# A change to a kernel

A Trainium2 kernel in raw Bass. Each change is traced through the code before it is run; then its result is given, and at the end why.

## The inputs

The reference program's inputs, by name, type and shape:

~~~text
L0_attn_x: float32 [32, 256, 128]
L0_attn_Wq: float32 [128, 128]
L0_attn_bq: float32 [128]
L0_attn_Wk: float32 [128, 128]
L0_attn_bk: float32 [128]
L0_attn_Wv: float32 [128, 128]
L0_attn_bv: float32 [128]
L0_attn_Wo: float32 [128, 128]
L0_attn_bo: float32 [128]
L0_ffn_w1_w: float32 [512, 128]
L0_ffn_w1_s: float32 [512]
L0_ffn_w2_w: float32 [512, 128]
L0_ffn_w2_s: float32 [512]
L0_ffn_h1_w: float32 [512, 512]
L0_ffn_h1_s: float32 [512]
L0_ffn_h2_w: float32 [512, 512]
L0_ffn_h2_s: float32 [512]
L0_ffn_w3_w: float32 [128, 512]
L0_ffn_w3_s: float32 [128]
~~~

## The kernel

This version passes the check below. Parts that the changes do not touch are left out, as marked.

~~~python
from contextlib import ExitStack
import numpy as np
import concourse.bass as bass
from concourse import mybir
F32 = mybir.dt.float32
F32R = mybir.dt.float32r
BF16 = mybir.dt.bfloat16
I32 = mybir.dt.int32
ALU = mybir.AluOpType
ACT = mybir.ActivationFunctionType
AX_X = mybir.AxisListType.X
P = 128
B, T, D = 32, 256, 128
H, HD = 16, 8
FF = 512
KT = FF // P
PAIRS = B // 2
TOK = 2 * T
TT = TOK // P
U, C = 4, 4
BIG = -(2.0 ** 100)
EPS = 1e-5
ROW_DATA, ROW_MAX, ROWS = 4, 28, 30
Q_PARTS, K_PARTS = "hlh", "hhl"
AFTER_S = {
    0: [("gu", 0), ("pv", 1, 3)], 1: [("gu", 1), ("araw", 1), ("ghi", 0)], 2: [("gu", 2), ("atr", 1), ("anorm", 1), ("ghi", 1)],
    3: [("gu", 3), ("ghi", 2)], 4: [("atT", 1), ("ghi", 3), ("table", "gelu")],
    5: [("wo",), ("h", 1, 0)], 6: [("h", 1, 1), ("qx",)], 7: [("h", 1, 2), ("qq",)],
    8: [("h", 1, 3)], 9: [("mT", 0), ("qhi",), ("qstack",)], 10: [("h", 2, 0), ("zt", 1), ("lnstat", 1), ("rstd", 1)],
    11: [("h", 2, 1)], 12: [("lnnorm", 1), ("h", 2, 2)], 13: [("h", 2, 3)], 14: [("qk",), ("table", "exp")],
}
AFTER_ST = {
    0: [("w3",)], 1: [("mT", 1), ("res2",)], 2: [("khi",), ("kstack",), ("qv",)], 4: [("zt", 2), ("lnstat", 2)], 5: [("rstd", 2)],
    6: [("x1t",)], 7: [("lnnorm", 2)], 8: [("xload",), ("x1split",)], 11: [("araw", 0)], 13: [("atr", 0), ("anorm", 0)],
    15: [("atT", 0), ("table", "silu")],
}
HP = H // 2
def make_schedule():
    steps = []
# ... lines 40 to 55 left out
SCHEDULE = make_schedule()
STAGE_L = [("pv", 1, 3), ("araw", 1), ("atr", 1), ("anorm", 1), ("atT", 1),
           ("wo",), ("zt", 1), ("lnstat", 1), ("rstd", 1), ("lnnorm", 1), ("x1t",), ("x1split",)]
PAIR_OF_STAGE = {"Q": 1, "A": 0, "L": -1, "F": -2, "X": 2, "T": 0}
def stage_of(s):
    if s in STAGE_L:
        return "L"
    if s[0] in ("qx", "qq", "qhi", "qstack", "qk", "khi", "kstack", "qv"):
        return "Q"
    if s[0] in ("gu", "ghi", "h", "w3", "res2", "zt", "lnstat", "rstd", "lnnorm"):
        return "F"
    return {"xload": "X", "table": "T"}.get(s[0], "A")
F_UNITS = [(n, m) for m in range(KT) for n in ("g", "u")] + [
    ("h", i, m) for i in (1, 2) for m in range(KT)] + [("w3",), ("zt", 2)]
F_BY_ACT = [u for u in F_UNITS if u[0] in "gh"]
ONE_KINDS = ("qx", "qq", "qk", "qv", "mT", "atr", "atT", "wo", "zt", "x1t")
TABLES = [s for s in SCHEDULE if s[0] == "table"]
ONE_UNITS = [s for s in SCHEDULE if s[0] in ONE_KINDS and s != ("zt", 2)]
def build_layer(nc, x, wq, wk, wv, wo, vecs, bv, w1, w2, h1, h2, w3, qrows, krows, out):
    ctx = ExitStack()
    with ctx:
        def sb(name, shape, dt=F32):
            return ctx.enter_context(nc.sbuf_tensor(name, shape, dt))
        def sem(name):
            return ctx.enter_context(nc.semaphore(name))
        class Signal:
            def __init__(self, name, per, unit=1):
                self.sem, self.per, self.unit = sem(name), per, unit
            def wait(self, eng, pair, k=None):
                v = (pair * self.per + (self.per if k is None else k)) * self.unit
                if isinstance(v, int) and v <= 0:
                    return
                eng.wait_ge(self.sem, v)
        wq_sb, wk_sb = sb("wq_sb", [P, D]), sb("wk_sb", [P, D])
        wv_sb, wo_sb = sb("wv_sb", [P, D]), sb("wo_sb", [P, D])
        vec_sb = sb("vec_sb", [P, 4 + 4 * KT])
        bq_scaled = sb("bq_scaled", [P, 1])
        bv_sb = sb("bv_sb", [P, D])
        ident = sb("ident", [P, P])
        ident_bf = sb("ident_bf", [P, P], BF16)
        mask2 = sb("mask2", [P, 2, P], BF16)
        neg_half = sb("neg_half", [P, TT])
        ones_col = sb("ones_col", [P, 1])
        SPLIT = (("w1", FF), ("w2", FF), ("h1", KT * FF), ("h2", KT * FF), ("w3", KT * D))
        w_hi = {n: sb(n + "_hi", [P, c], F32R) for n, c in SPLIT}
        w_lo = {n: sb(n + "_lo", [P, c], F32R) for n, c in SPLIT}
        lo_max = sb("lo_max", [P, sum(c for _, c in SPLIT) // FF])
        lo_all = sb("lo_all", [P, 1])
        lo_flag = sb("lo_flag", [1, 1])
        table_in, table_out = sb("table_in", [1, 1]), sb("table_out", [1, 1])
        x_tok = sb("x_tok", [P, TT, D])
        xT = [sb(f"xT{i}", [P, TOK]) for i in range(2)]
        qk32 = [sb("q32", [P, TOK]), sb("k32", [P, TOK])]
        qk_hi = [sb("q_hi", [P, TOK], F32R), sb("k_hi", [P, TOK], F32R)]
        qk_lo = [sb("q_lo", [P, TOK], F32R), sb("k_lo", [P, TOK], F32R)]
        qs = [sb(f"qs{i}", [P, U, TOK], F32R) for i in range(2)]
        ks = [sb(f"ks{i}", [P, U, TOK], F32R) for i in range(2)]
        vst = [sb(f"vst{i}", [P, TT, U, C, 32]) for i in range(2)]
        mx3 = sb("mx3", [P, C, U, 3])
        m32 = sb("m32", [P, 2, C, U])
        mhl = sb("mhl", [P, 2, C, 2, U])
        mT_sb = sb("mT_sb", [32, T], F32R)
# ... lines 118 to 127 left out
        rstd = [sb(f"rstd{i}", [P, TT]) for i in (1, 2)]
# ... lines 129 to 131 left out
        sg = sb("sg", [P, 2, TOK])
# ... lines 133 to 136 left out
        ps = ctx.enter_context(nc.psum_tensor("ps", [P, 8, TOK], F32))
        SCORE, FB, PVB, ONE = ((0, 1), (2, 3)), (4, 5), 6, 7
        LN_BANK = (ONE, FB[1])
        proj_in = sem("proj_in")
        rows_in = sem("rows_in")
        ffn_in = sem("ffn_in")
        bq_ready = sem("bq_ready")
        pool_const, vst_zero = sem("pool_const"), sem("vst_zero")
        rows_done = sem("rows_done")
        split_hi, split_lo, split_mx = sem("split_hi"), sem("split_lo"), sem("split_mx")
        lo_summed, lo_product, flag_ready = sem("lo_summed"), sem("lo_product"), sem("flag_ready")
        x_loaded = Signal("x_loaded", 1, 16)
        q_full = Signal("q_full", 4)
        xT_ready = Signal("xT_ready", 1)
        qk32_ready = Signal("qk32_ready", 2)
        qkhi_ready = Signal("qkhi_ready", 2)
        qklo_ready = Signal("qklo_ready", 2)
        v_ready = Signal("v_ready", 2)
        stacked = Signal("stacked", 24, 16)
        s_full = Signal("s_full", 2 * HP)
        s_free = Signal("s_free", 2 * HP)
        m_step = Signal("m_step", 8)
        mT_full = Signal("mT_full", 2)
        mT_ready = Signal("mT_ready", 2)
        m_sent = Signal("m_sent", 8, 16)
        t_full = Signal("t_full", 2 * HP)
        t_free = Signal("t_free", 2 * HP)
        masked = Signal("masked", 2 * HP)
        pv_done = Signal("pv_done", 8)
        raw_ready = Signal("raw_ready", 2)
        at_full = Signal("at_full", 4)
# ... lines 168 to 184 left out
        x1lo_ready = Signal("x1lo_ready", 1)
        h0hi_ready = Signal("h0hi_ready", KT)
        hhi_ready = Signal("hhi_ready", 2 * KT)
        hlo_ready = Signal("hlo_ready", 3 * KT)
        stored = Signal("stored", 1, 16)
        table_touched = Signal("table_touched", len(TABLES))
        one_read = {("qx",): (xT_ready, 1), ("qq",): (qk32_ready, 1), ("qk",): (qk32_ready, 2),
                    ("qv",): (v_ready, 2), ("mT", 0): (mT_ready, 1), ("mT", 1): (mT_ready, 2),
                    ("atr", 0): (rT_ready, 1), ("atr", 1): (rT_ready, 2),
                    ("atT", 0): (attT_ready, 1), ("atT", 1): (attT_ready, 2),
                    ("wo",): (zT_ready[0], 1), ("x1t",): (x1T_ready, 1), ("zt", 1): (ln_part[0], TT)}
        def wait_one(eng, s, t, stages, before):
            uses = [(v, t - 1) for v in ONE_UNITS if stage_of(v) in before]
            uses += [(v, t) for v in ONE_UNITS[:ONE_UNITS.index(s)] if stage_of(v) in stages]
            if uses:
                v, of = uses[-1]
                signal, k = one_read[v]
                signal.wait(eng, of + PAIR_OF_STAGE[stage_of(v)], k)
        def wait_score_banks(eng, n, pair):
            if n < 2:
                t_free.wait(eng, pair - 1, n - 2 + 2 * HP + 1)
            elif n < 2 * HP + 2:
                s_free.wait(eng, pair, n - 1)
            else:
                t_free.wait(eng, pair, n - 2 * HP - 1)
        def wait_f_bank(eng, unit, pair):
# ... lines 211 to 214 left out
            if last in F_BY_ACT:
                f_act.wait(eng, pair, F_BY_ACT.index(last) + 1)
            elif last == ("w3",):
                zT_ready[1].wait(eng, pair)
# ... lines 219 to 222 left out
        def first_slot(slot):
            slot(-1, 1, "QX", "")
        def later_slots(eng, slot):
            full = "ALQFX"
            slot(0, 0, "AQX", "QX")
            slot(1, 1, "ALQX", "AQX")
            slot(2, 0, full, "ALQX")
            slot(3, 1, full, full)
            with eng.Fori(0, (PAIRS - 6) // 2) as i:
                slot(2 * i + 4, 0, full, full)
                slot(2 * i + 5, 1, full, full)
            slot(PAIRS - 2, 0, "ALQF", full)
            slot(PAIRS - 1, 1, "ALF", "ALQF")
            slot(PAIRS, 0, "LF", "ALF")
            slot(PAIRS + 1, 1, "F", "LF")
        def steps(t, par, stages):
            for s in SCHEDULE:
                stage = stage_of(s)
                if stage in stages or stage == "T":
                    d = PAIR_OF_STAGE[stage]
                    yield s, t + d, (par + d) % 2
# ... lines 244 to 249 left out
        def carry(eng, name):
            eng.sem_inc(steps_passed[name], 1)
        block = ctx.enter_context(nc.Block())
        @block.sync
        def _(sp):
            def load_x(q):
                sp.dma_start(x_tok[:], x[q]).then_inc(x_loaded.sem, 16)
            load_x(0)
            for dst, src in ((wq_sb, wq), (vec_sb, vecs), (wk_sb, wk), (wv_sb, wv)):
                sp.dma_start(dst[:], src).then_inc(proj_in, 16)
            sp.dma_start(bv_sb[:], bv.broadcast_to([P, D])).then_inc(proj_in, 16)
            for i, src in enumerate((qrows, krows)):
                sp.dma_start(sg[:, i, :], src).then_inc(rows_in, 16)
            sp.dma_start(wo_sb[:], wo).then_inc(ffn_in, 16)
            src = {"w1": w1, "w2": w2, "h1": h1, "h2": h2, "w3": w3}
            for name, cols, buf in staged:
                sp.dma_start(buf, src[name][:, cols]).then_inc(ffn_in, 16)
            sp.wait_ge(rows_done, ROWS_DONE)
            def slot(t, par, stages, before):
                for s, q, p in steps(t, par, stages):
                    kind = s[0]
                    if kind == "xload":
                        q_full.wait(sp, q - 1, 1)
                        carry(sp, "sp")
                        load_x(q)
                    elif kind in ("qstack", "kstack"):
                        w = ("qstack", "kstack").index(kind)
                        stack = (qs, ks)[w][p]
                        t_full.wait(sp, q - 2)
                        carry(sp, "sp")
                        qklo_ready.wait(sp, q, w + 1)
                        carry(sp, "sp")
                        for part, letter in enumerate((Q_PARTS, K_PARTS)[w]):
                            src = (qk_hi if letter == "h" else qk_lo)[w]
                            for c in range(C):
                                r = 32 * c + ROW_DATA + HD * part
                                sp.dma_start(stack[r:r + HD, :, :].bitcast(F32),
                                             src[32 * c:32 * c + 32, :].bitcast(F32)
                                             ).then_inc(stacked.sem, 16)
                    elif kind == "mT":
                        b = s[1]
                        mT_ready.wait(sp, q, b + 1)
                        carry(sp, "sp")
                        for c in range(C):
                            r = 32 * c + ROW_MAX
                            sp.dma_start(qs[p][r:r + 2, :, b * T:(b + 1) * T].bitcast(F32),
                                         mT_sb[8 * c:8 * c + 8, :].bitcast(F32)).then_inc(m_sent.sem, 16)
                    elif kind == "lnnorm" and s[1] == 2:
                        ln_part[1].wait(sp, q)
                        carry(sp, "sp")
                        sp.dma_start(out[q], o_tok[:]).then_inc(stored.sem, 16)
            first_slot(slot)
            later_slots(sp, slot)
            stored.wait(sp, PAIRS - 1)
        @block.tensor
        def _(pe):
            def slot_program(split_weights):
# ... lines 307 to 319 left out
                def slot(t, par, stages, before):
                    for s, q, p in steps(t, par, stages):
# ... lines 322 to 329 left out
                        elif kind in ("qq", "qk"):
                            w = ("qq", "qk").index(kind)
                            xT_ready.wait(pe, q)
                            pe.matmul(ps[:, ONE, :], (wq_sb, wk_sb)[w][:], xT[p][:],
                                      start=True, stop=True).then_inc(q_full.sem, 1)
# ... lines 335 to 339 left out
                        elif kind == "s":
                            _, b, n = s
                            u, banks = n // 2, SCORE[n % 2]
                            if (b, n) == (0, 0):
                                stacked.wait(pe, q)
                            wait_score_banks(pe, HP * b + n, q)
                            for e, bank in enumerate(banks):
                                c = 2 * (n % 2) + e
                                qr = qs[p][32 * c:32 * c + ROW_MAX, u, b * T:(b + 1) * T]
                                kr = ks[p][32 * c:32 * c + ROW_MAX, u, b * T:(b + 1) * T]
                                pe.matmul(ps[:, bank, 0:T], qr[:, P:T], kr, start=True, stop=False,
                                          skip_group_check=True)
                                pe.matmul(ps[:, bank, T:T + P], qr[:, 0:P], kr[:, 0:P], start=False,
                                          stop=False, skip_group_check=True)
                                last = pe.matmul(ps[:, bank, P:T + P], ident_bf[:],
                                                 mask2[:].rearrange("p a k -> p (a k)"),
                                                 start=False, stop=True, skip_group_check=True)
                            last.then_inc(s_full.sem, 1)
                        elif kind == "mT":
                            b = s[1]
                            m_step.wait(pe, q, 4 * b + 4)
                            for it in range(2):
                                last = pe.transpose(ps[0:32, ONE, it * P:(it + 1) * P],
                                                    mhl[:, it].rearrange("p c a u -> p (c a u)"), ident[:])
                            last.then_inc(mT_full.sem, 1)
                        elif kind == "st":
                            _, b, n = s
                            u, banks = n // 2, SCORE[n % 2]
                            if n == 0:
                                m_sent.wait(pe, q, 4 * b + 4)
                            wait_score_banks(pe, 2 * HP + HP * b + n, q)
                            for e, bank in enumerate(banks):
                                c = 2 * (n % 2) + e
                                qr = qs[p][32 * c:32 * c + ROWS, u, b * T:(b + 1) * T]
                                kr = ks[p][32 * c:32 * c + ROWS, u, b * T:(b + 1) * T]
                                pe.matmul(ps[:, bank, 0:P], kr[:, P:T], qr[:, P:T], start=True, stop=False,
                                          skip_group_check=True)
                                last = pe.matmul(ps[:, bank, P:P + T], kr[:, 0:P], qr, start=False,
                                                 stop=True, skip_group_check=True)
                            last.then_inc(t_full.sem, 1)
                        elif kind == "pv":
                            _, b, u = s
                            half, odd = u // 2, u % 2
# ... lines 383 to 437 left out
                            def wait_hi(k):
                                if m == 0 and layer == 1:
                                    h0hi_ready.wait(pe, q, k + 1)
                                elif m == 0:
                                    hhi_ready.wait(pe, q, k + 1)
                            def wait_lo(k):
                                if m == 0:
                                    hlo_ready.wait(pe, q, KT * (layer - 1) + k + 1)
# ... lines 446 to 449 left out
                        elif kind == "w3":
                            wait_f_bank(pe, s, q)
                            ff_group(ps[:, FB[0], :], "w3", [k * D for k in range(KT)],
                                     lambda k: h_hi[0][:, k, :], lambda k: h_lo[0][:, k, :],
                                     lambda k: hhi_ready.wait(pe, q, KT + k + 1),
                                     lambda k: hlo_ready.wait(pe, q, 2 * KT + k + 1)
                                     ).then_inc(e_full.sem, 1)
                return slot
            pe.wait_ge(pool_const, POOL_CONSTS)
            pe.wait_ge(proj_in, 16 * PROJ_LOADS)
            first_slot(slot_program(split_weights=False))
            pe.wait_ge(lo_summed, 1)
            v_ready.wait(pe, 0)
            pe.matmul(ps[0:1, ONE, 0:1], lo_all[:], ones_col[:], start=True, stop=True).then_inc(lo_product, 1)
            pe.wait_ge(flag_ready, 1)
            flag = pe.value_load(lo_flag[0:1, 0:1].bitcast(I32))
            with pe.If(flag == 0):
                later_slots(pe, slot_program(split_weights=False))
            with pe.Else():
                later_slots(pe, slot_program(split_weights=True))
        @block.scalar
        def _(act):
            act.wait_ge(proj_in, 16 * PROJ_LOADS)
            nc.scalar.mul(bq_scaled[:], vec_sb[:, 0:1], float(HD) ** -0.5).then_inc(bq_ready, 1)
            act.wait_ge(bq_ready, 1)
            act.wait_ge(pool_const, POOL_CONSTS)
            def slot(t, par, stages, before):
                for s, q, p in steps(t, par, stages):
                    kind = s[0]
                    if kind == "qx":
                        q_full.wait(act, q, 1)
                        zT_ready[0].wait(act, q - 2)
                        nc.scalar.copy(xT[p][:], ps[:, ONE, :]).then_inc(xT_ready.sem, 1)
                    elif kind in ("qq", "qk"):
                        w = ("qq", "qk").index(kind)
                        q_full.wait(act, q, 2 + w)
                        qklo_ready.wait(act, q - 1, w + 1)
                        bias = vec_sb[:, 1:2] if w else bq_scaled[:]
                        nc.scalar.activation(qk32[w][:], ps[:, ONE, :], ACT.Identity, bias=bias,
                                             scale=1.0 if w else float(HD) ** -0.5
                                             ).then_inc(qk32_ready.sem, 1)
                    elif kind == "st":
                        _, b, n = s
                        u, c = n // 2, 2 * (n % 2)
                        first, last = SCORE[n % 2]
                        t_full.wait(act, q, HP * b + n + 1)
                        if c == 0:
                            pv_done.wait(act, q, U * (b - 1) + u + 1)
                        nc.scalar.activation(pt[u][:, c:c + 2, :], ps[:, first:last + 1, 0:3 * P],
                                             ACT.Exp).then_inc(t_free.sem, 1)
                    elif s == ("araw", 1):
                        pv_done.wait(act, q)
                        at_full.wait(act, q, 1)
                        nc.scalar.copy(raw[:], ps[:, PVB, :]).then_inc(raw_ready.sem, 1)
                    elif kind == "table":
                        table_touched.wait(act, t + 1, TABLES.index(s))
                        nc.scalar.activation(table_out[:], table_in[:],
                                             {"silu": ACT.Silu, "gelu": ACT.Gelu, "exp": ACT.Exp}[s[1]]
                                             ).then_inc(table_touched.sem, 1)
                    elif kind == "atr":
                        b = s[1]
                        at_full.wait(act, q, 2 * b + 1)
                        attn_ready.wait(act, q, 4 * b)
                        nc.scalar.copy(rT[:].rearrange("p a k -> p (a k)"), ps[:, ONE, :]
                                       ).then_inc(rT_ready.sem, 1)
                    elif kind == "atT":
                        b = s[1]
                        at_full.wait(act, q, 2 * b + 2)
                        if b == 0:
                            l_full.wait(act, q - 1, 1)
                        nc.scalar.copy(attT[:, b * T:(b + 1) * T], ps[:, ONE, 0:T]
                                       ).then_inc(attT_ready.sem, 1)
                    elif kind == "x1t":
                        l_full.wait(act, q)
                        zT_ready[1].wait(act, q - 2)
                        x1lo_ready.wait(act, q - 2)
                        nc.scalar.copy(x1T[p][:], ps[:, ONE, :]).then_inc(x1T_ready.sem, 1)
                    elif kind == "gu":
                        m = s[1]
                        unit = ("g", m)
                        f_full.wait(act, q, F_UNITS.index(unit) + 1)
                        f_dve.wait(act, q, m - 1)
                        nc.scalar.activation(sg[:, m % 2, :], ps[:, FB[unit[0] == "u"], :], ACT.Silu,
                                             scale=vec_sb[:, 4 + m:5 + m]).then_inc(f_act.sem, 1)
                    elif kind == "ghi":
                        m = s[1]
                        f_dve.wait(act, q, m + 1)
                        if m == 0:
                            e_full.wait(act, q - 1, 1)
                        nc.scalar.copy(h_hi[0][:, m, :], hf[:, m % 4, :]).then_inc(h0hi_ready.sem, 1)
                    elif kind == "h":
                        _, layer, m = s
                        n = layer * KT + m
                        f_full.wait(act, q, F_UNITS.index(s) + 1)
                        hlo_ready.wait(act, q, n - 3)
                        col = 4 + (1 + layer) * KT + m
                        nc.scalar.activation(hf[:, n % 4, :], ps[:, FB[m % 2], :], ACT.Gelu,
                                             scale=vec_sb[:, col:col + 1]).then_inc(f_act.sem, 1)
                        if (layer, m) == (1, 0):
                            f_full.wait(act, q - 1)
                        f_act.wait(act, q, n + 1)
                        nc.scalar.copy(h_hi[layer % 2][:, m, :], hf[:, n % 4, :]).then_inc(hhi_ready.sem, 1)
            first_slot(slot)
            act.wait_ge(ffn_in, 16 * (1 + len(staged)))
            for name, cols, buf in staged:
                nc.scalar.copy(w_hi[name][:, cols], buf).then_inc(split_hi, 1)
            later_slots(act, slot)
        @block.vector
        def _(dve):
            dve.wait_ge(rows_in, 32)
            for i in range(2):
                for w, stack in enumerate((qs[i], ks[i])):
                    for u in range(U):
                        nc.vector.tensor_copy(stack[:, u, :], sg[:, w, :]).then_inc(rows_done, 1)
            dve.wait_ge(vst_zero, 2)
            for i in range(2):
                for odd in range(2):
                    for j in range(TT):
                        nc.vector.memset(vst[i][:, j, odd::2, :, 16 * odd + HD:16 * odd + HD + 1],
                                         1.0).then_inc(rows_done, 1)
            dve.wait_ge(rows_done, ROWS_DONE)
            dve.wait_ge(proj_in, 16 * PROJ_LOADS)
            dve.wait_ge(pool_const, POOL_CONSTS)
            def slot(t, par, stages, before):
                for s, q, p in steps(t, par, stages):
                    kind = s[0]
                    if kind in ("qhi", "khi"):
                        w = ("qhi", "khi").index(kind)
                        qk32_ready.wait(dve, q, w + 1)
                        stacked.wait(dve, q - 1)
                        nc.vector.tensor_copy(qk_hi[w][:], qk32[w][:]).then_inc(qkhi_ready.sem, 1)
                        qkhi_ready.wait(dve, q, w + 1)
                        nc.vector.tensor_tensor(qk_lo[w][:], qk32[w][:], qk_hi[w][:].bitcast(F32),
                                                ALU.subtract).then_inc(qklo_ready.sem, 1)
                    elif kind == "qv":
                        q_full.wait(dve, q, 4)
                        pv_done.wait(dve, q - 2)
                        pv = ps[:, ONE, :].rearrange("p (j v e c d) -> p j v e c d", j=TT, v=2, e=2, c=C)
                        bb = bv_sb[:].rearrange("p (j v e c d) -> p j v e c d", j=1, v=2, e=2, c=C)
                        vv = vst[p][:].rearrange("p j (v e) c d -> p j v e c d", e=2)
                        for odd in range(2):
                            nc.vector.tensor_tensor(
                                vv[:, :, :, odd, :, 16 * odd:16 * odd + HD],
                                pv[:, :, :, odd],
                                bb[:, :, :, odd].broadcast_to([P, TT, 2, C, HD]),
                                ALU.add).then_inc(v_ready.sem, 1)
                    elif kind == "s":
                        _, b, n = s
# ... lines 598 to 606 left out
                    elif kind == "max":
                        b = s[1]
                        s_free.wait(dve, q, HP * (b + 1))
                        nc.vector.tensor_tensor(m32[:, 1], mx3[:, :, :, 0], mx3[:, :, :, 1],
                                                ALU.max).then_inc(m_step.sem, 1)
                        nc.vector.tensor_copy(m32[:, 0], mx3[:, :, :, 2]).then_inc(m_step.sem, 1)
                        m_step.wait(dve, q, 4 * b + 2)
                        mT_full.wait(dve, q, b)
                        nc.vector.tensor_scalar(mhl[:, :, :, 0].bitcast(F32R), m32[:], -1.0, None,
                                                ALU.mult).then_inc(m_step.sem, 1)
                        m_step.wait(dve, q, 4 * b + 3)
                        for it in range(2):
                            last = nc.vector.scalar_tensor_tensor(
                                out=mhl[:, it, :, 1], in0=m32[:, it], scalar=-1.0,
                                in1=mhl[:, it, :, 0], op0=ALU.mult, op1=ALU.subtract)
                        last.then_inc(m_step.sem, 1)
                    elif kind == "mT":
                        b = s[1]
                        mT_full.wait(dve, q, b + 1)
                        m_sent.wait(dve, q, 4 * b)
                        nc.vector.tensor_copy(mT_sb[:], ps[0:32, ONE, 0:T]).then_inc(mT_ready.sem, 1)
                    elif s == ("araw", 0):
                        pv_done.wait(dve, q, 4)
                        at_full.wait(dve, q - 1, 3)
                        nc.vector.tensor_copy(raw[:], ps[:, PVB, :]).then_inc(raw_ready.sem, 1)
                    elif kind == "anorm":
                        b = s[1]
                        rT_ready.wait(dve, q, b + 1)
                        rv = rT[:].rearrange("p a (c e k) -> p a c e k", c=C, e=2)
                        nc.vector.reciprocal(rec[:], rv[:, :, :, :, HD]).then_inc(rec_ready.sem, 1)
                        rec_ready.wait(dve, q, b + 1)
                        at_full.wait(dve, q, 2 * b)
                        for half in range(2):
                            for it in range(2):
# ... lines 641 to 643 left out
                                nc.vector.tensor_tensor(
                                    o, rv[:, a, :, :, 0:HD],
                                    rec[:, a].unsqueeze(3).broadcast_to([P, C, 2, HD]),
                                    ALU.mult).then_inc(attn_ready.sem, 1)
                    elif kind == "wo":
                        l_full.wait(dve, q, 1)
                        l_full.wait(dve, q - 1, 2)
                        nc.vector.scalar_tensor_tensor(
                            out=zT[0][:], in0=ps[:, ONE, :], scalar=vec_sb[:, 2:3],
                            in1=xT[p][:], op0=ALU.add, op1=ALU.add).then_inc(zT_ready[0].sem, 1)
                    elif kind == "lnstat":
                        n = s[1] - 1
# ... lines 656 to 660 left out
                        for j in range(TT):
                            if j == 0:
                                ln_stats[n].wait(dve, q)
                                carry(dve, "dve")
                            nc.vector.bn_aggr(mv[n][:, j, :], st6[n][:, j, :]).then_inc(ln_mv[n].sem, 1)
                    elif kind == "lnnorm":
                        n = s[1] - 1
# ... lines 668 to 673 left out
                        for j in range(TT):
                            nc.vector.tensor_scalar(
                                dst[:, j, :], ps[:, LN_BANK[n], j * P:(j + 1) * P], mv[n][:, j, 0:1],
                                rstd[n][:, j:j + 1], ALU.subtract, ALU.mult).then_inc(ln_part[n].sem, 1)
                    elif kind == "x1split":
                        x1T_ready.wait(dve, q)
                        f_full.wait(dve, q - 1, 2 * KT)
                        nc.vector.tensor_copy(x1hi[:], x1T[p][:]).then_inc(x1hi_ready.sem, 1)
                        x1hi_ready.wait(dve, q)
                        nc.vector.tensor_tensor(x1lo[:], x1T[p][:], x1hi[:].bitcast(F32),
                                                ALU.subtract).then_inc(x1lo_ready.sem, 1)
                    elif kind == "gu":
                        m = s[1]
                        unit = ("u", m)
                        f_full.wait(dve, q, F_UNITS.index(unit) + 1)
                        f_act.wait(dve, q, F_BY_ACT.index(("g", m)) + 1)
                        hlo_ready.wait(dve, q, m - 3)
                        nc.vector.scalar_tensor_tensor(
                            out=hf[:, m % 4, :], in0=ps[:, FB[unit[0] == "u"], :],
                            scalar=vec_sb[:, 4 + KT + m:5 + KT + m], in1=sg[:, m % 2, :],
                            op0=ALU.mult, op1=ALU.mult).then_inc(f_dve.sem, 1)
                    elif kind == "res2":
                        e_full.wait(dve, q, 1)
                        e_full.wait(dve, q - 1, 2)
                        nc.vector.scalar_tensor_tensor(
                            out=zT[1][:], in0=ps[:, FB[0], :], scalar=vec_sb[:, 3:4],
                            in1=x1T[p][:], op0=ALU.mult, op1=ALU.add).then_inc(zT_ready[1].sem, 1)
            first_slot(slot)
            dve.wait_ge(ffn_in, 16 * (1 + len(staged)))
            for n, (name, cols, buf) in enumerate(staged):
                dve.wait_ge(split_hi, n + 1)
                nc.vector.tensor_tensor(w_lo[name][:, cols], buf, w_hi[name][:, cols].bitcast(F32),
                                        ALU.subtract).then_inc(split_lo, 1)
                dve.wait_ge(split_lo, n + 1)
                nc.vector.tensor_reduce(lo_max[:, n:n + 1], w_lo[name][:, cols].bitcast(F32), AX_X, ALU.max,
                                        apply_absolute_value=True).then_inc(split_mx, 1)
            dve.wait_ge(split_mx, len(staged))
            nc.vector.tensor_reduce(lo_all[:], lo_max[:], AX_X, ALU.max).then_inc(lo_summed, 1)
            dve.wait_ge(lo_product, 1)
            nc.vector.tensor_copy(lo_flag[:], ps[0:1, ONE, 0:1]).then_inc(flag_ready, 1)
            later_slots(dve, slot)
        @block.gpsimd
        def _(pool):
            nc.gpsimd.memset(ident[:], 0.0).then_inc(pool_const, 1)
            nc.gpsimd.memset(ident_bf[:], 0.0).then_inc(pool_const, 1)
            nc.gpsimd.memset(mask2[:], 0.0).then_inc(pool_const, 1)
            nc.gpsimd.memset(neg_half[:], -0.5).then_inc(pool_const, 1)
            nc.gpsimd.memset(ones_col[:], 1.0).then_inc(pool_const, 1)
            nc.gpsimd.memset(table_in[:], 0.0).then_inc(pool_const, 1)
            pool.wait_ge(pool_const, 6)
            for m in (ident, ident_bf):
                nc.gpsimd.affine_select(out=m[:], in_=m[:], compare_op=ALU.not_equal, fill=1.0, base=0,
                                        pattern=[[-1, P]], channel_multiplier=1).then_inc(pool_const, 1)
            nc.gpsimd.affine_select(out=mask2[:], in_=mask2[:], compare_op=ALU.is_ge, fill=BIG, base=0,
                                    pattern=[[0, 2], [-1, P]], channel_multiplier=1).then_inc(pool_const, 1)
            for i in range(2):
                nc.gpsimd.memset(vst[i][:], 0.0).then_inc(vst_zero, 1)
            def slot(t, par, stages, before):
                for s, q, p in steps(t, par, stages):
                    kind = s[0]
                    if kind == "sel":
                        _, b, n = s
                        u, c = n // 2, 2 * (n % 2)
                        t_free.wait(pool, q, HP * b + n + 1)
                        carry(pool, "pool")
                        diag = pt[u][:, c:c + 2, 0:2 * P]
                        nc.gpsimd.affine_select(out=diag, in_=diag, compare_op=ALU.is_ge, fill=0.0, base=0,
                                                pattern=[[0, 2], [0, 2], [1, P]],
                                                channel_multiplier=-1).then_inc(masked.sem, 1)
                    elif kind == "rstd":
                        n = s[1] - 1
                        ln_mv[n].wait(pool, q)
                        carry(pool, "pool")
                        nc.gpsimd.tensor_scalar(ve[n][:], mv[n][:, :, 1], EPS, None, ALU.add
                                                ).then_inc(ln_ve[n].sem, 1)
                        ln_ve[n].wait(pool, q)
                        nc.gpsimd.tensor_tensor(rstd[n][:], ve[n][:], neg_half[:], ALU.pow
                                                ).then_inc(ln_rstd[n].sem, 1)
                    elif kind in ("gu", "h"):
                        layer, m = (0, s[1]) if kind == "gu" else (s[1], s[2])
                        n = layer * KT + m
                        if layer:
                            hhi_ready.wait(pool, q, n - KT + 1)
                        else:
                            h0hi_ready.wait(pool, q, m + 1)
                        nc.gpsimd.tensor_tensor(h_lo[layer % 2][:, m, :], hf[:, n % 4, :],
                                                h_hi[layer % 2][:, m, :].bitcast(F32),
                                                ALU.subtract).then_inc(hlo_ready.sem, 1)
            first_slot(slot)
            later_slots(pool, slot)
PROJ_LOADS = 5
POOL_CONSTS = 9
ROWS_DONE = 4 * U + 4 * TT
def stack_rows():
    pos = np.tile(np.arange(T), 2).astype(np.float32)
    q = np.zeros((C, 32, TOK), np.float32)
    k = np.zeros((C, 32, TOK), np.float32)
    q[:, 0], k[:, 0] = 1.0, pos
    q[:, 1], k[:, 1] = -pos, 1.0
    for row, edge in ((2, 64), (3, 192)):
        q[:, row], k[:, row] = np.where(pos < edge, BIG, 0.0), (pos >= edge)
    k[:, ROW_MAX:ROW_MAX + 2] = 1.0
    return q.reshape(P, TOK), k.reshape(P, TOK)
def kernel(**inputs):
    import concourse.bacc as _bacc
    from concourse import mybir as _mybir
    from concourse.bass_utils import run_bass_kernel_spmd as _run
    a = {k: np.asarray(v) for k, v in inputs.items()}
    order = np.arange(D).reshape(U, C, HD).transpose(1, 2, 0).reshape(-1)
    def tiles(w):
        o, i = w.shape
        return w.T.reshape(i // P, P, o).transpose(1, 0, 2).reshape(P, -1)
    vecs = np.concatenate(
        [a["L0_attn_bq"][order].reshape(P, 1), a["L0_attn_bk"][order].reshape(P, 1),
         a["L0_attn_bo"].reshape(P, 1), a["L0_ffn_w3_s"].reshape(P, 1)]
        + [a[n].reshape(KT, P).T for n in ("L0_ffn_w1_s", "L0_ffn_w2_s", "L0_ffn_h1_s", "L0_ffn_h2_s")], axis=1)
    qrows, krows = stack_rows()
    arrays = {
        "x": a["L0_attn_x"].reshape(PAIRS, TT, P, D).transpose(0, 2, 1, 3),
        "wq": a["L0_attn_Wq"][order].T, "wk": a["L0_attn_Wk"][order].T,
        "wv": a["L0_attn_Wv"].T, "wo": a["L0_attn_Wo"].T,
        "vecs": vecs, "bv": a["L0_attn_bv"].reshape(1, D),
        "w1": tiles(a["L0_ffn_w1_w"]), "w2": tiles(a["L0_ffn_w2_w"]),
        "h1": tiles(a["L0_ffn_h1_w"]), "h2": tiles(a["L0_ffn_h2_w"]), "w3": tiles(a["L0_ffn_w3_w"]),
        "qrows": qrows, "krows": krows,
    }
    nc = _bacc.Bacc("TRN2", target_bir_lowering=False, num_devices=1)
    feed, args = {}, []
    for name, v in arrays.items():
        feed[f"in_{name}"] = np.ascontiguousarray(v)
        args.append(nc.dram_tensor(f"in_{name}", v.shape, _mybir.dt.from_np(v.dtype), kind="ExternalInput").ap())
    out = nc.dram_tensor("out_0", (PAIRS, P, TT, D), F32, kind="ExternalOutput").ap()
    build_layer(nc, *args, out)
    r = _run(nc, [feed], core_ids=[0])
    got = np.asarray(r.results[0]["out_0"])
    return got.reshape(PAIRS, P, TT, D).transpose(0, 2, 1, 3).reshape(B, T, D)
~~~

## The check

Each version is built for the chip and then run in the instruction-level simulator with its race detector on. The run must end, and the outputs must be finite and agree with the reference within bounds. A version can fail by a data race, a semaphore race, a deadlock, NaN or inf, wrong values, a read of memory that it has not written, or a refusal by the build. The simulator fills memory that was never written with NaN and refuses most reads of bytes that still belong to an earlier tile.

## Change 1, to the kernel above

~~~diff
--- before.py
+++ after.py
@@ -20,17 +20,18 @@
 U, C = 4, 4
 BIG = -(2.0 ** 100)
 EPS = 1e-5
-ROW_DATA, ROW_MAX, ROWS = 4, 28, 30
 Q_PARTS, K_PARTS = "hlh", "hhl"
+MAX_FIRST, MAX_STEP = 15, 16
 AFTER_S = {
-    0: [("gu", 0), ("pv", 1, 3)], 1: [("gu", 1), ("araw", 1), ("ghi", 0)], 2: [("gu", 2), ("atr", 1), ("anorm", 1), ("ghi", 1)],
-    3: [("gu", 3), ("ghi", 2)], 4: [("atT", 1), ("ghi", 3), ("table", "gelu")],
-    5: [("wo",), ("h", 1, 0)], 6: [("h", 1, 1), ("qx",)], 7: [("h", 1, 2), ("qq",)],
-    8: [("h", 1, 3)], 9: [("mT", 0), ("qhi",), ("qstack",)], 10: [("h", 2, 0), ("zt", 1), ("lnstat", 1), ("rstd", 1)],
-    11: [("h", 2, 1)], 12: [("lnnorm", 1), ("h", 2, 2)], 13: [("h", 2, 3)], 14: [("qk",), ("table", "exp")],
+    0: [("gu", 0), ("pv", 1, 3), ("qx",)], 1: [("gu", 1), ("araw", 1), ("ghi", 0), ("qq",)],
+    2: [("gu", 2), ("atr", 1), ("anorm", 1), ("ghi", 1)],
+    3: [("gu", 3), ("ghi", 2), ("qk",)], 4: [("atT", 1), ("ghi", 3), ("table", "gelu")],
+    5: [("wo",), ("h", 1, 0), ("qstack",)], 6: [("h", 1, 1), ("kstack",)], 7: [("h", 1, 2), ("qv",)],
+    8: [("h", 1, 3)], 9: [("mT", 0)], 10: [("h", 2, 0), ("zt", 1), ("lnstat", 1), ("rstd", 1)],
+    11: [("h", 2, 1)], 12: [("lnnorm", 1), ("h", 2, 2)], 13: [("h", 2, 3)], 14: [("table", "exp")],
 }
 AFTER_ST = {
-    0: [("w3",)], 1: [("mT", 1), ("res2",)], 2: [("khi",), ("kstack",), ("qv",)], 4: [("zt", 2), ("lnstat", 2)], 5: [("rstd", 2)],
+    0: [("w3",)], 1: [("mT", 1), ("res2",)], 4: [("zt", 2), ("lnstat", 2)], 5: [("rstd", 2)],
     6: [("x1t",)], 7: [("lnnorm", 2)], 8: [("xload",), ("x1split",)], 11: [("araw", 0)], 13: [("atr", 0), ("anorm", 0)],
     15: [("atT", 0), ("table", "silu")],
 }
@@ -60,7 +61,7 @@
 def stage_of(s):
     if s in STAGE_L:
         return "L"
-    if s[0] in ("qx", "qq", "qhi", "qstack", "qk", "khi", "kstack", "qv"):
+    if s[0] in ("qx", "qq", "qstack", "qk", "kstack", "qv"):
         return "Q"
     if s[0] in ("gu", "ghi", "h", "w3", "res2", "zt", "lnstat", "rstd", "lnnorm"):
         return "F"
@@ -91,6 +92,7 @@
         vec_sb = sb("vec_sb", [P, 4 + 4 * KT])
         bq_scaled = sb("bq_scaled", [P, 1])
         bv_sb = sb("bv_sb", [P, D])
+        qk_bias = [bq_scaled[:], vec_sb[:, 1:2]]
         ident = sb("ident", [P, P])
         ident_bf = sb("ident_bf", [P, P], BF16)
         mask2 = sb("mask2", [P, 2, P], BF16)
@@ -103,9 +105,9 @@
         lo_all = sb("lo_all", [P, 1])
         lo_flag = sb("lo_flag", [1, 1])
         table_in, table_out = sb("table_in", [1, 1]), sb("table_out", [1, 1])
+        no_max = sb("no_max", [32, TOK], F32R)
         x_tok = sb("x_tok", [P, TT, D])
         xT = [sb(f"xT{i}", [P, TOK]) for i in range(2)]
-        qk32 = [sb("q32", [P, TOK]), sb("k32", [P, TOK])]
         qk_hi = [sb("q_hi", [P, TOK], F32R), sb("k_hi", [P, TOK], F32R)]
         qk_lo = [sb("q_lo", [P, TOK], F32R), sb("k_lo", [P, TOK], F32R)]
         qs = [sb(f"qs{i}", [P, U, TOK], F32R) for i in range(2)]
@@ -148,17 +150,16 @@
         x_loaded = Signal("x_loaded", 1, 16)
         q_full = Signal("q_full", 4)
         xT_ready = Signal("xT_ready", 1)
-        qk32_ready = Signal("qk32_ready", 2)
         qkhi_ready = Signal("qkhi_ready", 2)
         qklo_ready = Signal("qklo_ready", 2)
         v_ready = Signal("v_ready", 2)
-        stacked = Signal("stacked", 24, 16)
+        stacked = Signal("stacked", 7, 16)
         s_full = Signal("s_full", 2 * HP)
         s_free = Signal("s_free", 2 * HP)
         m_step = Signal("m_step", 8)
         mT_full = Signal("mT_full", 2)
         mT_ready = Signal("mT_ready", 2)
-        m_sent = Signal("m_sent", 8, 16)
+        m_sent = Signal("m_sent", 2, 16)
         t_full = Signal("t_full", 2 * HP)
         t_free = Signal("t_free", 2 * HP)
         masked = Signal("masked", 2 * HP)
@@ -188,7 +189,7 @@
         hlo_ready = Signal("hlo_ready", 3 * KT)
         stored = Signal("stored", 1, 16)
         table_touched = Signal("table_touched", len(TABLES))
-        one_read = {("qx",): (xT_ready, 1), ("qq",): (qk32_ready, 1), ("qk",): (qk32_ready, 2),
+        one_read = {("qx",): (xT_ready, 1), ("qq",): (qklo_ready, 1), ("qk",): (qklo_ready, 2),
                     ("qv",): (v_ready, 2), ("mT", 0): (mT_ready, 1), ("mT", 1): (mT_ready, 2),
                     ("atr", 0): (rT_ready, 1), ("atr", 1): (rT_ready, 2),
                     ("atT", 0): (attT_ready, 1), ("atT", 1): (attT_ready, 2),
@@ -281,19 +282,17 @@
                         carry(sp, "sp")
                         for part, letter in enumerate((Q_PARTS, K_PARTS)[w]):
                             src = (qk_hi if letter == "h" else qk_lo)[w]
-                            for c in range(C):
-                                r = 32 * c + ROW_DATA + HD * part
-                                sp.dma_start(stack[r:r + HD, :, :].bitcast(F32),
-                                             src[32 * c:32 * c + 32, :].bitcast(F32)
-                                             ).then_inc(stacked.sem, 16)
+                            sp.dma_start(stack[part::4, :, :].bitcast(F32),
+                                         src[:].bitcast(F32)).then_inc(stacked.sem, 16)
+                        if w == 0:
+                            sp.dma_start(stack[MAX_FIRST::MAX_STEP, :, :].bitcast(F32),
+                                         no_max[:].bitcast(F32)).then_inc(stacked.sem, 16)
                     elif kind == "mT":
                         b = s[1]
                         mT_ready.wait(sp, q, b + 1)
                         carry(sp, "sp")
-                        for c in range(C):
-                            r = 32 * c + ROW_MAX
-                            sp.dma_start(qs[p][r:r + 2, :, b * T:(b + 1) * T].bitcast(F32),
-                                         mT_sb[8 * c:8 * c + 8, :].bitcast(F32)).then_inc(m_sent.sem, 16)
+                        sp.dma_start(qs[p][MAX_FIRST::MAX_STEP, :, b * T:(b + 1) * T].bitcast(F32),
+                                     mT_sb[:].bitcast(F32)).then_inc(m_sent.sem, 16)
                     elif kind == "lnnorm" and s[1] == 2:
                         ln_part[1].wait(sp, q)
                         carry(sp, "sp")
@@ -345,8 +344,8 @@
                             wait_score_banks(pe, HP * b + n, q)
                             for e, bank in enumerate(banks):
                                 c = 2 * (n % 2) + e
-                                qr = qs[p][32 * c:32 * c + ROW_MAX, u, b * T:(b + 1) * T]
-                                kr = ks[p][32 * c:32 * c + ROW_MAX, u, b * T:(b + 1) * T]
+                                qr = qs[p][32 * c:32 * c + 32, u, b * T:(b + 1) * T]
+                                kr = ks[p][32 * c:32 * c + 32, u, b * T:(b + 1) * T]
                                 pe.matmul(ps[:, bank, 0:T], qr[:, P:T], kr, start=True, stop=False,
                                           skip_group_check=True)
                                 pe.matmul(ps[:, bank, T:T + P], qr[:, 0:P], kr[:, 0:P], start=False,
@@ -366,12 +365,12 @@
                             _, b, n = s
                             u, banks = n // 2, SCORE[n % 2]
                             if n == 0:
-                                m_sent.wait(pe, q, 4 * b + 4)
+                                m_sent.wait(pe, q, b + 1)
                             wait_score_banks(pe, 2 * HP + HP * b + n, q)
                             for e, bank in enumerate(banks):
                                 c = 2 * (n % 2) + e
-                                qr = qs[p][32 * c:32 * c + ROWS, u, b * T:(b + 1) * T]
-                                kr = ks[p][32 * c:32 * c + ROWS, u, b * T:(b + 1) * T]
+                                qr = qs[p][32 * c:32 * c + 32, u, b * T:(b + 1) * T]
+                                kr = ks[p][32 * c:32 * c + 32, u, b * T:(b + 1) * T]
                                 pe.matmul(ps[:, bank, 0:P], kr[:, P:T], qr[:, P:T], start=True, stop=False,
                                           skip_group_check=True)
                                 last = pe.matmul(ps[:, bank, P:P + T], kr[:, 0:P], qr, start=False,
@@ -457,6 +456,7 @@
                 return slot
             pe.wait_ge(pool_const, POOL_CONSTS)
             pe.wait_ge(proj_in, 16 * PROJ_LOADS)
+            pe.wait_ge(bq_ready, 2)
             first_slot(slot_program(split_weights=False))
             pe.wait_ge(lo_summed, 1)
             v_ready.wait(pe, 0)
@@ -471,7 +471,8 @@
         def _(act):
             act.wait_ge(proj_in, 16 * PROJ_LOADS)
             nc.scalar.mul(bq_scaled[:], vec_sb[:, 0:1], float(HD) ** -0.5).then_inc(bq_ready, 1)
-            act.wait_ge(bq_ready, 1)
+            nc.scalar.mul(wq_sb[:], wq_sb[:], float(HD) ** -0.5).then_inc(bq_ready, 1)
+            act.wait_ge(bq_ready, 2)
             act.wait_ge(pool_const, POOL_CONSTS)
             def slot(t, par, stages, before):
                 for s, q, p in steps(t, par, stages):
@@ -483,11 +484,9 @@
                     elif kind in ("qq", "qk"):
                         w = ("qq", "qk").index(kind)
                         q_full.wait(act, q, 2 + w)
-                        qklo_ready.wait(act, q - 1, w + 1)
-                        bias = vec_sb[:, 1:2] if w else bq_scaled[:]
-                        nc.scalar.activation(qk32[w][:], ps[:, ONE, :], ACT.Identity, bias=bias,
-                                             scale=1.0 if w else float(HD) ** -0.5
-                                             ).then_inc(qk32_ready.sem, 1)
+                        stacked.wait(act, q - 1)
+                        nc.scalar.activation(qk_hi[w][:], ps[:, ONE, :], ACT.Identity, bias=qk_bias[w]
+                                             ).then_inc(qkhi_ready.sem, 1)
                     elif kind == "st":
                         _, b, n = s
                         u, c = n // 2, 2 * (n % 2)
@@ -557,6 +556,7 @@
         @block.vector
         def _(dve):
             dve.wait_ge(rows_in, 32)
+            nc.vector.tensor_scalar(no_max[:], sg[0:32, 0, :], 0.0, None, ALU.mult).then_inc(rows_done, 1)
             for i in range(2):
                 for w, stack in enumerate((qs[i], ks[i])):
                     for u in range(U):
@@ -573,14 +573,13 @@
             def slot(t, par, stages, before):
                 for s, q, p in steps(t, par, stages):
                     kind = s[0]
-                    if kind in ("qhi", "khi"):
-                        w = ("qhi", "khi").index(kind)
-                        qk32_ready.wait(dve, q, w + 1)
-                        stacked.wait(dve, q - 1)
-                        nc.vector.tensor_copy(qk_hi[w][:], qk32[w][:]).then_inc(qkhi_ready.sem, 1)
+                    if kind in ("qq", "qk"):
+                        w = ("qq", "qk").index(kind)
                         qkhi_ready.wait(dve, q, w + 1)
-                        nc.vector.tensor_tensor(qk_lo[w][:], qk32[w][:], qk_hi[w][:].bitcast(F32),
-                                                ALU.subtract).then_inc(qklo_ready.sem, 1)
+                        nc.vector.scalar_tensor_tensor(
+                            out=qk_lo[w][:], in0=ps[:, ONE, :], scalar=qk_bias[w],
+                            in1=qk_hi[w][:].bitcast(F32), op0=ALU.add, op1=ALU.subtract
+                            ).then_inc(qklo_ready.sem, 1)
                     elif kind == "qv":
                         q_full.wait(dve, q, 4)
                         pv_done.wait(dve, q - 2)
@@ -623,7 +622,7 @@
                     elif kind == "mT":
                         b = s[1]
                         mT_full.wait(dve, q, b + 1)
-                        m_sent.wait(dve, q, 4 * b)
+                        m_sent.wait(dve, q, b)
                         nc.vector.tensor_copy(mT_sb[:], ps[0:32, ONE, 0:T]).then_inc(mT_ready.sem, 1)
                     elif s == ("araw", 0):
                         pv_done.wait(dve, q, 4)
@@ -763,16 +762,16 @@
             later_slots(pool, slot)
 PROJ_LOADS = 5
 POOL_CONSTS = 9
-ROWS_DONE = 4 * U + 4 * TT
+ROWS_DONE = 1 + 4 * U + 4 * TT
 def stack_rows():
     pos = np.tile(np.arange(T), 2).astype(np.float32)
     q = np.zeros((C, 32, TOK), np.float32)
     k = np.zeros((C, 32, TOK), np.float32)
-    q[:, 0], k[:, 0] = 1.0, pos
-    q[:, 1], k[:, 1] = -pos, 1.0
-    for row, edge in ((2, 64), (3, 192)):
+    q[:, 3], k[:, 3] = 1.0, pos
+    q[:, 7], k[:, 7] = -pos, 1.0
+    for row, edge in ((11, 64), (19, 192)):
         q[:, row], k[:, row] = np.where(pos < edge, BIG, 0.0), (pos >= edge)
-    k[:, ROW_MAX:ROW_MAX + 2] = 1.0
+    k[:, MAX_FIRST::MAX_STEP] = 1.0
     return q.reshape(P, TOK), k.reshape(P, TOK)
 def kernel(**inputs):
     import concourse.bacc as _bacc
~~~

### Trace

1. Hunks in order, without judgement.
- Constants: `ROW_*` go; `MAX_FIRST, MAX_STEP = 15, 16` arrive.
- `AFTER_S`/`AFTER_ST`: `qx` moves from S6 to S0, `qq` S7 to S1, `qk` S14 to S3, `qstack` S9 to S5, `kstack` ST2 to S6, `qv` ST2 to S7. `qhi` and `khi` go.
- `stage_of` drops those two kinds.
- `qk_bias` is a list of two APs. `no_max` [32, 512] F32R is added; `q32`, `k32` go.
- Signals: `qk32_ready` goes, `stacked` per 24 to 7, `m_sent` per 8 to 2. `one_read` for `qq`, `qk` uses `qklo_ready`.
- SP: strided-partition DMAs into `qs`/`ks`, plus a `no_max` DMA and one `mT` DMA.
- PE: score operands take 32 rows; the `m_sent` count changes and a `bq_ready` wait is added.
- ACT: `wq_sb` scaled in place; `qk_hi` written directly from bank ONE.
- DVE: `no_max` produced; `qk_lo` formed from bank ONE; `m_sent` count.
- Host: `ROWS_DONE` and row positions.

2. Does the new row layout agree everywhere? `order` puts partition 32c + 4d + u. `stack[part::4, :, :]` has 32 rows × 4 u × 512, matched with `src[:]` of 128 × 512: source partition 4r + u goes to row 4r + part, u. With r = 8c + d this is row 32c + 4d + part, as the heads need. Parts 0, 1, 2 leave rows 3 mod 4, where constants sit at 3, 7, 11, 19 and maxima at 15, 31. `[15::16]` has 8 rows, × 4 u = 32, the partition count of `no_max` and of `mT_sb`, whose rows are (c a u). Rows 23 and 27 are zero in both stacks. The layout agrees. Dim 0 alone steps partitions on the SBUF side, as the Trainium skill's DMA rules require.

3. Do stale maxima reach `s`, which now reads all 32 rows? `no_max` is finite data times 0.0, written before `rows_done` reaches 33 (1 + 16 + 16), and SP waits for `ROWS_DONE`. It lands in `qs[p]` after `t_full.wait(sp, q - 2)` and before `stacked.wait(pe, q)`. The product with k = 1 is zero. The `mT` DMA for b = 0 touches columns 0:256, while `s` of b = 1 reads 256:512, disjoint bytes.

4. Do the counts add up? Q stack: 3 + 1 = 4 DMAs; K stack: 3; total 7. `m_sent`: one per b, so PE waits (2q + b + 1) × 16. DVE `m_sent.wait(dve, q, b)` precedes the next `mT_sb` write, so b = 1's DMA cannot start until b = 0's has landed. `bq_ready` reaches 2 from two ACT instructions, and PE waits for 2 before reading `wq_sb`. These close.

5. Is bank ONE read by ACT and DVE at once in `qq`? DVE waits `qkhi_ready.wait(dve, q, w + 1)`, which ACT's read increments at completion. The next PE writer waits on `qklo_ready` through `one_read`. `qk_hi` is rewritten only after `stacked.wait(act, q - 1)`, and `qk_lo` behind that by `qkhi_ready`. The new DVE instruction has one PSUM tensor, one SBUF tensor and a [P, 1] scalar, which is legal. Its bias `bq_scaled` was finished before ACT's slots, since ACT waits `bq_ready` at 2.

6. Are the moved units still behind what they wait for? Part of `make_schedule` is left out; the keys 0..14 and 0..15 fit the 16 `s` and 16 `st` units, and the reading here is that an entry follows the unit of that key.
- First slot, t = -1: `qx` is pair 0. `zT_ready[0].wait(act, -2)` gives a negative value and returns.
- t = 0, stages "AQX": `qx` is pair 1. `zT_ready[0].wait(act, -1)` gives 0 and returns. `xload` for pair 2 waits `q_full.wait(sp, 1, 1)`, reached at S0.
- t = 1, stages "ALQX": `qx` is pair 2, at S0. ACT executes `zT_ready[0].wait(act, q - 2)`, pair 0, value 0 × 1 + 1 = 1.

7. Who raises `zT_ready[0]` to 1? Only DVE `wo`: `.then_inc(zT_ready[0].sem, 1)`. `wo` is in `STAGE_L`, offset -1, so pair 0's `wo` runs in slot t = 1, at S5. Slot 0 has no "L", so it cannot have come earlier. In the old order `qx` at S6 followed `wo` at S5; now `qx` at S0 precedes it.

8. Can DVE `wo` of pair 0 run while ACT is stopped at S0? It waits `l_full.wait(dve, q, 1)`, which needs PE's `wo`, after S5. The increment line is left out, but the operand is the `wo` product in bank ONE. PE meets `qq` of pair 2 first, after S1: `xT_ready.wait(pe, q)`, value 3. `xT_ready` is raised only by ACT's `qx` copy, and pair 2's copy is the third. ACT's third copy sits behind `zT_ready[0] >= 1`.
The cycle is ACT `qx`(2) → DVE `wo`(0) → PE `wo`(0) → PE `qq`(2) → ACT `qx`(2). A second one exists: ACT's own `araw`, `atr` and `atT` of b = 1 at S1, S2 and S4 come after `qx` in ACT's stream, and bank ONE or the attention output cannot reach `wo` without them.

9. Is the wait superfluous, so that some other signal satisfies it? `xT` has two buffers, and `qx` of pair 2 overwrites `xT[0]`, which DVE `wo` of pair 0 reads as `in1=xT[p][:]`. The wait is a true reuse dependence, its threshold is unchanged, and it is unmet at S0. No timing alters it.

10. Do the other moved units hold? `qv` at S7 waits `pv_done.wait(dve, q - 2)`; in slot 1 that is pair 0, whose last `pv` is at S0, ahead of it on PE. `qstack` at S5 waits `t_full` of pair t - 1, complete in the previous slot. `qk` at S3 needs `stacked` of pair t, issued in slot t - 1. These close, so only `qx` is out of place.

11. Weighing: layout, counts and bank order close in steps 2 to 5. Slots -1 and 0 show no fault. The circular wait in slot 1 is certain on every schedule and comes before any output is stored. The forecast is that the run stops with ACT, PE and DVE waiting on one another.

Verdict before the run: it deadlocks (chance of passing: 3 in 100).

### Result

The version deadlocked.

~~~text
DeadlockException: Deadlock detected!
simulate(): machine quiescent with 9 timeline(s) still parked — deadlock:
  Core 0: ACT waits for DVE, DVE waits for ACT.
  The program has branches, so an instruction said to be still to come may never run.
  Core 0: ACT is stuck at I-9029 (TensorCopy, kernel.py:483): zT1_ready (Sem141) is 0 and must be >= 1. DVE I-10565 (TensorScalarPtr, kernel.py:650) would add 1, but comes 12 instructions after I-10545, where DVE is stuck; 7 more instructions would add to it.
  Core 0: DVE is stuck at I-10545 (TensorScalarPtr, kernel.py:579): qkhi_ready (Sem116) is 4 and must be >= 5. ACT I-9035 (Activation, kernel.py:488) would add 1, but comes 4 instructions after I-9029, where ACT is stuck; 11 more instructions would add to it.
  Core 0: PE is stuck at I-715 (EventSemaphore, just before kernel.py:332): xT_ready (Sem115) is 2 and must be >= 3. ACT I-9029 (TensorCopy, kernel.py:483) would add 1, but ACT is stuck at it; 5 more instructions would add to it.
  Core 0: SP is stuck at I-114 (EventSemaphore, just before kernel.py:285): qklo_ready (Sem117) is 4 and must be >= 5. DVE I-10545 (TensorScalarPtr, kernel.py:579) would add 1, but DVE is stuck at it; 11 more instructions would add to it.
  Core 0: PL is stuck at I-11961 (EventSemaphore, just before kernel.py:746): ln1_mv (Sem145) is 0 and must be >= 4. DVE I-
~~~

## Trying a fix

Steps 7 and 8 found this: ACT's `zT1_ready` 0, needing 1, is pair 2's `qx` at S0, ahead of `wo` at S5. PE's `xT_ready` 2 of 3 and DVE's `qkhi_ready` 4 of 5 belong to pair 2's `qq`. The PL line is cut.

~~~diff
--- before.py
+++ after.py
@@ -24,9 +24,10 @@
 MAX_FIRST, MAX_STEP = 15, 16
 AFTER_S = {
-    0: [("gu", 0), ("pv", 1, 3), ("qx",)], 1: [("gu", 1), ("araw", 1), ("ghi", 0), ("qq",)],
+    0: [("gu", 0), ("pv", 1, 3)], 1: [("gu", 1), ("araw", 1), ("ghi", 0)],
     2: [("gu", 2), ("atr", 1), ("anorm", 1), ("ghi", 1)],
-    3: [("gu", 3), ("ghi", 2), ("qk",)], 4: [("atT", 1), ("ghi", 3), ("table", "gelu")],
-    5: [("wo",), ("h", 1, 0), ("qstack",)], 6: [("h", 1, 1), ("kstack",)], 7: [("h", 1, 2), ("qv",)],
-    8: [("h", 1, 3)], 9: [("mT", 0)], 10: [("h", 2, 0), ("zt", 1), ("lnstat", 1), ("rstd", 1)],
+    3: [("gu", 3), ("ghi", 2)], 4: [("atT", 1), ("ghi", 3), ("table", "gelu")],
+    5: [("wo",), ("h", 1, 0)], 6: [("h", 1, 1), ("qx",)], 7: [("h", 1, 2), ("qq",)],
+    8: [("h", 1, 3), ("qk",), ("qv",)], 9: [("mT", 0), ("qstack",), ("kstack",)],
+    10: [("h", 2, 0), ("zt", 1), ("lnstat", 1), ("rstd", 1)],
     11: [("h", 2, 1)], 12: [("lnnorm", 1), ("h", 2, 2)], 13: [("h", 2, 3)], 14: [("table", "exp")],
 }
~~~

With `qx` at S6, `wo` at S5 can raise `zT_ready[0]` first. The order `qx`, `qq`, `qk`, `qv` keeps the `q_full` counts, and all four leave bank ONE before `zt` takes it at S10. The stacks still precede the next slot, and no count or allocation changes. The main risk is a fault in a later slot that the deadlock hid, or an ordering in the left-out lines. Slot 0 already exercised the new layout, so passing is likely. Chance of passing: 85 in 100.

The patched version passed the check.

The pass confirms that the wait in slot 1 can be met and that no second fault showed; the patched version was not run on a chip. The patch cures the fault. It gives up the early places: `qx`, `qq` and `qk` go to keys 6, 7 and 8, `qv` to 8, both stacks to 9. `qk`, `kstack` and `qv` still precede their original places, and the new layout and merged kinds stay. No place was tested alone.

## Why change 1 failed

The deciding rule comes from the code and the message: each engine's stream is in order, and here the increment sits behind a wait that needs it. Before the change `("wo",)` at key 5 preceded `("qx",)` at key 6, so the reuse wait on `xT` could be met. The Trainium skill's "Debugging Trainium Hangs" names unsatisfiable semaphore waits as a cause of hangs, so a chip would hang too (not run).

The trace in hindsight. The forecast was right. Steps 6 to 8 decided it, with the threshold 1 for pair 0 and `wo` placed after `qx` in slot 1.

Step 10 is false in "so only `qx` is out of place": `qq` at key 1 and `qk` at key 3 wait for the same pair's `xT`, whose copy has to follow `wo` at key 5, so they too stood too early, and the repair moves all three.

Step 8's first cycle, through PE, is real, but it leaves out the shorter one in the message: DVE itself stops at `qq` of pair 2, ahead of `wo`. That step rests partly on the unprinted `l_full` increment, and step 6 on the partly printed `make_schedule`; the result bears out the placement. The row layout and DMA counts of steps 2 to 4 stand unchanged in the patched version, which passed this check.

To carry over. When a schedule change moves a unit earlier, evaluate each of its waits in the first slot where the threshold becomes positive, and check that the increments it needs can be reached, on every engine that leads to them, without anything that itself depends on that wait having passed.
